# A change to a kernel

A Trainium2 kernel in raw Bass. Each change is traced through the code before it is run; then its result is given, and at the end why.

## The inputs

From the reference program:

~~~python
kernel_name = 'mk_seq_postln_d1_jaxref_r8_557d6e'
~~~

The reference program's inputs, by name, type and shape:

~~~text
L0_attn_x: float32 [8, 512, 128]
L0_attn_Wq: float32 [128, 128]
L0_attn_Wk: float32 [128, 64]
L0_attn_Wv: float32 [128, 64]
L0_attn_Wo: float32 [128, 128]
L0_attn_lambda_q1: float32 [4]
L0_attn_lambda_k1: float32 [4]
L0_attn_lambda_q2: float32 [4]
L0_attn_lambda_k2: float32 [4]
L0_attn_rms_w: float32 [8]
L0_ffn_router_w: float32 [128, 8]
L0_ffn_router_b: float32 [8]
L0_ffn_w1: float32 [8, 128, 1024]
L0_ffn_w2: float32 [8, 512, 128]
~~~

## The kernel

This version passes the check below. Parts that the changes do not touch are left out, as marked.

~~~python
import math
from contextlib import ExitStack
import numpy as np
import concourse.bass as bass
from concourse import mybir
F32 = mybir.dt.float32
BF16 = mybir.dt.bfloat16
U32 = mybir.dt.uint32
I32 = mybir.dt.int32
ALU = mybir.AluOpType
ACT = mybir.ActivationFunctionType
AX = mybir.AxisListType
B, T, E = 8, 512, 128
P = 128
H, KVH = 16, 8
HD = E // H // 2
NI = T // P
NX = 8
FFN = 512
NF = FFN // P
LAMBDA_INIT = 0.8 - 0.6 * math.exp(-0.3 * 12)
RMS_EPS, LN_EPS = 1e-6, 1e-5
MASKED = -1e30
BIG = 3e38
MINUS_ONES = float(np.uint32(0xBF80BF80).view(np.float32))
Q_PART = [0, 0, 0, 1, 1, 2]
K_PART = [0, 1, 2, 0, 1, 0]
TERMS = len(Q_PART)
L = 64
NB = T // L
KROWS = TERMS * HD
MAXROWS = 3
VW = 2 * HD + 1
SUPER = KVH // 2
NS = B * SUPER
CH = [0, 8, 1, 7, 2, 6, 3, 5, 4]
NC = len(CH)
NU = 2 * NC
LAG = 2
PHASES = NS + LAG
# ... lines 41 to 51 stand in the diff
NSLOT = B * T // SLOT + NX - 1
NTILE = B * T // P
PAD = T + SLOT
REGION = B * T + PAD
GROUP_BATCH = [B - 3, B - 2, B - 1]
FULL = [-((NX * (SLOT - 1) - T * (b + 1)) // SLOT) for b in GROUP_BATCH[:2]]
COUNT = [FULL[0], FULL[1] - FULL[0], NSLOT - FULL[1]]
FIRST = [0, FULL[0], FULL[1]]
BLOCKS = B * T // P + NX - 1 - 2 * FULL[1]
SHORT = 2 * COUNT[2] - BLOCKS
PAIRS = COUNT[2] - SHORT
ORDER = list(range(COUNT[2]))
COLUMN = list(range(FIRST[2])) + [FIRST[2] + i for i in ORDER]
WIDE = [2] * FIRST[2] + [2 if i < PAIRS else 1 for i in ORDER]
def before(j, steps):
    return sum(steps(i) for i in range(j))
def ln_before(j):
    return before(j, lambda i: 2 + 3 * WIDE[i])
def norm_before(j):
    return before(j, lambda i: WIDE[i])
def roots_before(j):
    return before(j, lambda i: 1 + WIDE[i])
def outs_before(j, par):
    return before(j, lambda i: 16 * WIDE[i] if i % 2 == par else 0)
SORTED_ROWS = NX * REGION + PAD
RING = 4
# ... lines 78 to 95 stand in the diff
    for b in range(B - 1):
        for name, (lag, first, steps) in JOBS.items():
            if b == B - 3 and name == "place":
                first = 8
            if b == B - 2 and name in JOBS_SHORT:
                lag, first = JOBS_SHORT[name]
                if (SUPER * b + lag, first) == (g, u):
                    for k in range(steps):
                        yield name, b, k
            else:
                k = (g - SUPER * b - lag) * NU + u - first
                if 0 <= k < steps:
                    yield name, b, k
def chain_at(name, g, t):
    for b in range(B - 1):
        lag, slot = {B - 3: CHAIN_GROUP, B - 2: CHAIN_SHORT}.get(b, CHAIN)[name]
        if (SUPER * b + lag, slot) == (g, t):
            return b
    return None
def uses(g, t):
    found = []
    for slot, name, lag in PAIR_USES:
        if slot == t and 0 <= g - lag < NS and (name, g - lag) not in TAIL_NO:
            found.append((name, g - lag))
    for slot, name, lag in BATCH_USES:
        b = (g - lag) // SUPER
        if slot == t and (g - lag) % SUPER == 0 and 1 <= b < B:
            found.append((name, b))
    for name in CHAIN_USES:
        b = chain_at(name, g, t)
# ... lines 126 to 128 left out
def rings():
    nat, st, nat_out, st_out = {}, {}, 0, 0
    nat_at, st_at = [], []
    for g in range(PHASES):
        for t in range(NC):
            if g < NS:
# ... lines 135 to 138 left out
            if 0 <= g - LAG < NS:
                for u in (2 * t, 2 * t + 1):
                    st["exp", g - LAG, u] = len(st_at)
# ... lines 142 to 155 left out
def build(nc, xT, x, wq, wv, wo, lam, rms, router_w, router_b, w12, c_rope, c_sign, c_ident, c_mask, c_tri, c_iota,
          c_rows, c_pad, out):
    with ExitStack() as ctx:
# ... lines 159 to 162 left out
        def sem(name):
            return ctx.enter_context(nc.semaphore(name))
        qk_parts = nc.dram_tensor("qk_parts", (B, 2, TERMS, HD // 2, 2, SUPER * 2, 4, T), BF16).ap()
        max_rows = nc.dram_tensor("max_rows", (NS, 2, 3, 2, 2, NB, L), BF16).ap()
# ... lines 167 to 183 left out
        lam_d = sb("lam_d", [P, 4])
# ... lines 185 to 191 left out
        xr = sb("xr", [P, 4, T])
        rot = sb("rot", [P, 2, T])
# ... lines 194 to 230 left out
        BT = [P, NI, NX]
        logit = sb("logit", BT)
        less = sb("less", BT)
        chance = sb("chance", BT)
# ... lines 235 to 284 left out
        xr_flat = xr[:, :, :].rearrange("p i t -> p (i t)")
        xs = xr_flat[:, 0:XS].rearrange("p (n a d) -> p n a d", n=RING, a=SLOT // P)
        xst = xr_flat[:, XS:XS + 2 * SLOT].rearrange("p (n t) -> p n t", n=2)
        w_slots = [wbuf[:, n, :] for n in range(RING)] + \
                  [work[:, 3 * FFN * n:3 * FFN * n + 3 * FFN] for n in range(WRING - RING)]
        sa = sb("sa", [P, NF, SLOT])
        u_s = sb("u_s", [P, 2, NF, SLOT])
        ymix, ynorm = (sb(name, [P, 2, SLOT // P, E]) for name in ("ymix", "ynorm"))
        bst2 = sb("bst2", [P, SLOT // P, 6])
        bag2 = sb("bag2", [P, 2, SLOT // P, 2])
        var2 = sb("var2", [P, 2, SLOT // P])
        rstd2 = sb("rstd2", [P, 2, SLOT // P])
        shift2 = sb("shift2", [P, 2, SLOT // P])
        banks = [bank(f"bank{i}") for i in range(8)]
        nat_b, st_b, pv_b = banks[0:3], banks[3:7], banks[7]
        s_wq = sem("s_wq")
        s_wv = sem("s_wv")
        s_bits = sem("s_bits")
        s_sign = sem("s_sign")
        s_rope = sem("s_rope")
        s_spread = sem("s_spread")
        s_early = sem("s_early")
        s_rows = sem("s_rows")
        s_const = sem("s_const")
        s_kminus = sem("s_kminus")
        s_xt = sem("s_xt")
        s_xn = sem("s_xn")
        s_half = sem("s_half")
        s_mzero = sem("s_mzero")
        s_vzero = sem("s_vzero")
        s_lam = sem("s_lam")
        s_lexp = sem("s_lexp")
        s_won = sem("s_won")
        s_first = sem("s_first")
        s_xr = sem("s_xr")
        s_swap = sem("s_swap")
        s_rot = sem("s_rot")
        s_split = [sem("s_split_q"), sem("s_split_k")]
        s_written = [sem("s_written_q"), sem("s_written_k")]
        s_vaug = sem("s_vaug")
        s_qd = [sem(f"s_qd{i}") for i in range(SUPER)]
        s_kd = [sem(f"s_kd{i}") for i in range(SUPER)]
        s_nat = sem("s_nat")
        s_nfree = sem("s_nfree")
        s_mt = sem("s_mt")
        s_msp = sem("s_msp")
        s_mw = sem("s_mw")
        s_mrow = [sem(f"s_mrow{i}") for i in range(SUPER)]
        s_st = sem("s_st")
        s_sfree = sem("s_sfree")
        s_pv = sem("s_pv")
        s_ot = sem("s_ot")
        s_low = sem("s_low")
        s_floor = sem("s_floor")
        s_post = sem("s_post")
        s_rstd = sem("s_rstd")
        s_ss = sem("s_ss")
        s_sum = sem("s_sum")
        s_newton = sem("s_newton")
        s_bn = sem("s_bn")
        s_x1 = sem("s_x1")
        s_tail = sem("s_tail")
        s_tfree = sem("s_tfree")
        s_zero = sem("s_zero")
        s_rt = sem("s_rt")
        s_rexp = sem("s_rexp")
        s_total = sem("s_total")
        s_pos = sem("s_pos")
        s_group = sem("s_group")
# ... lines 354 to 375 left out
        def wait(eng, s, n):
            if not isinstance(n, int) or n > 0:
                eng.wait_ge(s, n)
# ... lines 379 to 409 left out
        consts = [(ident[:, :], c_ident), (wo_s[:, :], wo),
# ... lines 411 to 418 left out
        def rotated(bn, a):
            return 6 * (bn - 1) + 3 * a
        def write_part(eng, bn, a, only, done=None):
            wait(eng, s_split[a], 4 * bn + PART_DONE[only])
            for term, part in TERMS_OF[a]:
                if part == only:
                    eng.dma_start(qk_parts[bn, a, term].rearrange("d f x w t -> (d f x w) t"),
                                  parts[:, a, part, :]).then_inc(done or s_written[a], 16)
        def write_parts(eng, bn, a):
            for part in range(len(PART_DONE)):
                write_part(eng, bn, a, part)
        def group_of(s, r):
            return L * (s % SUPER // 2) + L // 2 * r
        def load_rows(eng, dst, s, a, done):
            for r in range(2):
                lo = group_of(s, r)
                eng.dma_start(dst[lo:lo + KROWS, s % 2].rearrange("p v j t -> p (v j t)"),
                              qk_parts[s // SUPER, a, :, :, :, 2 * (s % SUPER) + r].rearrange("m d f w t -> (m d f) (w t)"))\
                    .then_inc(done, 16)
        STORED = 16 * TERMS
        EARLY = 16 * K_PART.count(0)
        def written(a, batches):
            return STORED * batches - (EARLY if a and batches else 0)
        LOADED = 16 * 2
        MAXED = 16 * 2
        @block.sync
        def _(sp):
            def max_out(s):
                wait(sp, s_sfree, ST_OUT[ST_NO["turn_max", s]])
                for j in range(2):
                    sp.dma_start(max_rows[s, :, :, :, j].rearrange("r k v q l -> (r k v) q l"),
                                 mturn[:, L * j:L * j + L]).then_inc(s_mw, 16)
            def max_in(s):
                wait(sp, s_mw, 32 * (s + 1))
                for r in range(2):
                    lo = group_of(s, r) + KROWS
                    sp.dma_start(qd[lo:lo + MAXROWS, s % 2].rearrange("p v j t -> p (v j t)"),
                                 max_rows[s, r].rearrange("k v j q l -> k (v j q l)")).then_inc(s_mrow[s % SUPER], 16)
            sp.dma_start(xt_s[:, :], xT[:, 0]).then_inc(s_xt, 16)
            def swap(bn, a):
                wait(sp, s_sfree, ST_OUT[ST_NO["qk"[a], bn]])
                for half in range(2):
                    lo, other = P // 2 * half, P // 2 * (1 - half)
                    sp.dma_start(xr[lo:lo + P // 2, 2 * a + 1, :], rot[other:other + P // 2, a, :]).then_inc(s_swap, 16)
            def operands(s):
                b, q = s // SUPER, s % SUPER
                if s >= SUPER:
                    wait(sp, s_st, ST_NO["exp", s - SUPER, NU - 1] + 1)
                for a, dst, done in ((1, kd, s_kd), (0, qd, s_qd)):
                    if s or a:
                        wait(sp, s_written[a], written(a, b + 1))
                        load_rows(sp, dst, s, a, done[q])
            sp.dma_start(bits[:, :, :], c_mask).then_inc(s_bits, 16)
            write_parts(sp, 0, 0)
            write_part(sp, 0, 1, 2)
            sp.wait_ge(s_kminus, 1)
            sp.wait_ge(s_early, EARLY)
            operands(0)
            sp.wait_ge(s_first, 3)
            sp.dma_start(xt_s[:, :], xT[:, 1]).then_inc(s_xt, 16)
            for g in range(PHASES):
                if g == 2:
# ... lines 481 to 492 stand in the diff
                        write_parts(sp, batch_of(g, a - 3), a)
                b = batch_of(g, -2)
                if b and b + 1 < B:
                    wait(sp, s_sfree, ST_OUT[ST_NO["v", b]])
                    sp.dma_start(xt_s[:, :], xT[:, b + 1]).then_inc(s_xt, 16)
                for b in range(B - 1):
                    if g == SUPER * b + (CHAIN_SHORT if b == B - 2 else CHAIN)["wo"][0] + 1:
                        emptied(sp, "wo", b)
                        sp.dma_start(xn[:, :, :], x[(b + 1) * T:(b + 2) * T, :].rearrange("(i p) d -> p i d", p=P))\
                            .then_inc(s_xn, 16)
            def weights(j):
                if j in FIRST:
                    sp.wait_ge(s_es, FIRST.index(j) + 1)
                if j == RING:
                    sp.wait_ge(s_pv, NPV * NS)
                wait(sp, s_y, j - WRING + 1)
                c = COLUMN[j]
                row = sp.value_load(es_i[0:1, c:c + 1], min_val=0, max_val=(NX - 1) * P)
                sp.dma_start(w_slots[j % WRING], w12[bass.ds(row, P), :]).then_inc(s_wg[j % WRING], 16)
            AHEAD = {RING: list(range(RING, FIRST[2])), FIRST[2]: [FIRST[2]]}
            BEHIND, k = {}, FIRST[2] + 1
            for j in range(FIRST[2], NSLOT):
                BEHIND[j] = list(range(k, min(k + 1 + (j - FIRST[2]) % 2, NSLOT, j + WRING)))
                k += len(BEHIND[j])
            for j in range(RING):
                weights(j)
            wait(sp, s_rot, rotated(B, 0))
            for j in range(NSLOT):
                if j == RING:
                    sp.wait_ge(s_pad, 1)
# ... lines 523 to 545 left out
        def _(pe):
# ... lines 547 to 550 left out
            def mask(bk, lo, h, wide, table, first, step, cols, start):
                for c in range(2):
                    pe.matmul(bk[L * c:L * c + L, :].rearrange("p (n t) -> p n t", t=L)[:, first:first + step * (wide - 1) + 1:step, cols],
                              unit_h[lo:lo + L // 2, h, :], table[lo:lo + L // 2, h, 0:wide, cols],
                              start=start, stop=True, skip_group_check=not start)
            def nat_mask(s, u):
                i = CH[u // 2]
                bk, lo = nat_bank(s, u), group_of(s, u % 2)
                first, step, wide = (NB - 1 - i, i, 2) if 0 < i < NB else (NB - 1, 1, 1)
                mask(bk, lo, 0, wide, mask_h, first, step, slice(0, L), True)
                mask(bk, lo, 1, wide, mask_h, first, step, slice(L // 2, L), False)
            def nat_part(s, u, second):
                i = CH[u // 2]
                bk, lo, wa = nat_bank(s, u), group_of(s, u % 2), L * (NB - i)
                n, cols, keys = (i - 1, slice(wa, T), T - wa) if second else (NB - 1 - i, slice(0, wa), wa)
                for c in range(2):
                    m = pe.matmul(bk[L * c:L * c + L, cols], qd[lo:lo + KROWS, s % 2, second, c, L * n:L * n + L],
                                  kd[lo:lo + KROWS, s % 2, second, c, 0:keys],
                                  start=False, stop=True, skip_group_check=True)
                return m
            def st_mask(s, u):
                i = CH[u // 2]
                bk, lo = st_bank(s, u), group_of(s, 1 - u % 2)
                step, wide = (NB - i, 2) if 0 < i < NB else (NB, 1)
                mask(bk, lo, 1, wide, turned_h, 0, step, slice(0, L), True)
                mask(bk, lo, 0, wide, turned_h, 0, step, slice(0, L // 2), False)
            def st_part(s, u, second):
                i = CH[u // 2]
                bk, lo, wa = st_bank(s, u), group_of(s, 1 - u % 2), L * (NB - i)
                n, cols, queries = (NB - i, slice(wa, T), slice(wa, T)) if second else (i, slice(0, wa), slice(L * i, T))
                for c in range(2):
                    m = pe.matmul(bk[L * c:L * c + L, cols],
                                  kd[lo:lo + KROWS + MAXROWS, s % 2, second, c, L * n:L * n + L],
                                  qd[lo:lo + KROWS + MAXROWS, s % 2, second, c, queries],
                                  start=False, stop=True, skip_group_check=True)
                return m
            def scores(g, u):
                i = CH[u // 2]
                has_nat, has_st = g < NS, 0 <= g - LAG < NS
# ... lines 590 to 595 left out
                if has_st:
                    s = g - LAG
# ... lines 598 to 602 left out
                for second in order:
# ... lines 604 to 607 left out
                    if has_st:
                        m = st_part(g - LAG, u, second)
                        if second == order[-1]:
                            m.then_inc(s_st, 1)
            def pv(s, piece):
                kv, vb = 2 * (s % SUPER), (s // SUPER) % 2
                step, lo, hi = PIECES[piece]
                of = STEPS[step]
                wait(pe, s_sfree, ST_OUT[ST_NO["exp", s, 2 * max(of) + 1]])
                if piece == 0:
# ... lines 618 to 620 left out
                for v in range(2):
                    pos = of[v]
                    kb = CH[pos] if v == 0 else NB - CH[pos]
                    for r in range(2):
                        t = 2 * v + r
                        back = L * kb if v == 0 else 0
                        m = pe.matmul(pv_b[32 * t:32 * t + 32, lo:hi], v_aug[:, vb, kv + v, kb, :],
                                      prob[:, pos, r, lo - back:hi - back],
                                      start=piece == 0, stop=True, skip_group_check=True)
                m.then_inc(s_pv, 1)
            def project_first(a, bk):
                wait(pe, s_xr, 2)
                for c in range(4):
                    lo, f = 32 * c, c % 2
                    pe.matmul(bk[lo:lo + 32, :], wq_s[:, 2 * a, lo:lo + 32], xr[:, 2 * f, :], start=True, stop=False)
                wait(pe, s_xr, 4)
                wait(pe, s_sign, 16 + a + 1)
                for c in range(4):
                    lo, f = 32 * c, c % 2
                    m = pe.matmul(bk[lo:lo + 32, :], wq_s[:, 2 * a + 1, lo:lo + 32], xr[:, 2 * f + 1, :], start=False,
# ... lines 641 to 646 left out
            def use(name, n):
# ... lines 648 to 654 left out
                if name == "turn_max":
# ... lines 656 to 658 left out
                elif name == "turn_ot":
# ... lines 660 to 663 left out
                elif name == "turn_attn":
# ... lines 665 to 668 left out
                elif name == "wo":
                    pe.wait_ge(s_won, 1)
                    emptied(pe, "turn_attn", n)
# ... lines 672 to 674 left out
                elif name == "turn_x1":
# ... lines 676 to 678 left out
                elif name == "router":
                    emptied(pe, "turn_x1", n)
# ... lines 681 to 684 left out
                elif name == "rank":
# ... lines 686 to 721 left out
            for g in range(PHASES):
                for t in range(NC):
# ... lines 724 to 727 left out
                    if g < len(WARM):
                        warm(sum(WARM[g][t:t + 1]))
                    if 0 <= g - LAG < NS:
                        for piece in PV_AT.get(t, []):
                            pv(g - LAG, piece)
                    if 0 <= g - LAG - 1 < NS:
                        for piece in PV_TAIL_AT.get(t, []):
                            pv(g - LAG - 1, piece)
            def turn_x(j):
                k, n = j // RING, j % RING
                if j == 0:
                    wait(pe, s_sfree, ST_OUT[-1])
                wait(pe, s_xs[n], 16 * (k + 1))
                wait(pe, s_xst, j)
                for a in range(WIDE[j]):
                    m = pe.transpose(banks[4][:, a * P:(a + 1) * P], xs[:, n, a, 0:E], ident[:, :])
                m.then_inc(s_xturn, 1)
            def hidden(j, between=None):
                k, n = j // RING, j % RING
                if j == 0:
                    wait(pe, s_nfree, NAT_OUT[-1])
                wait(pe, s_xst, j + 1)
                wait(pe, s_wg[j % WRING], 16 * (j // WRING + 1))
                for f in range(NF):
                    wait(pe, s_u, NF * (j - 1) + f + 1)
                    for h in range(2):
                        m = pe.matmul(banks[f][:, h * SLOT:h * SLOT + P * WIDE[j]],
                                      w_slots[j % WRING][:, h * FFN + f * P:h * FFN + (f + 1) * P], xst[:, n % 2, 0:P * WIDE[j]],
                                      start=h == 0, stop=True, skip_group_check=h == 1)
                    m.then_inc(s_h, 1)
                    if between and between[0] == f:
                        use(between[1], B - 1)
            def down(j):
                n = j % RING
                wait(pe, s_u, NF * (j + 1))
                if j >= 2:
                    wait(pe, s_ln, ln_before(j - 2) + 1 + WIDE[j - 2])
                for a in range(WIDE[j]):
                    for f in range(NF):
                        m = pe.matmul(banks[5 + n % 2][:, a * P:(a + 1) * P],
                                      u_s[:, n % 2, f, a * P:(a + 1) * P],
# ... lines 769 to 775 stand in the diff
            hidden(0)
            turn_x(1)
            hidden(1)
            turn_x(2)
            down(0)
            use("turn_attn", B - 1)
            hidden(2, (0, "wo"))
            turn_x(3)
            down(1)
            use("turn_x1", B - 1)
            hidden(3, (0, "router"))
            use("rank", B - 1)
            turn_x(4)
            down(2)
            hidden(4)
            turn_x(5)
            down(3)
            hidden(5)
            turn_x(6)
            down(4)
            hidden(6)
            turn_x(7)
            down(5)
            for j in range(FIRST[2], NSLOT):
                hidden(j)
                if j + 1 < NSLOT:
                    turn_x(j + 1)
                down(j - 1)
            down(NSLOT - 1)
        @block.scalar
        def _(act):
# ... lines 807 to 810 left out
            def exp(s, u):
# ... lines 812 to 814 left out
                if s:
                    piece = max(n for n in range(NPV) if pos in STEPS[PIECES[n][0]])
                    wait(act, s_pv, NPV * (s - 1) + piece + 1)
                nc.scalar.activation(prob[:, pos, r, :], st_b[no % ST_RING][:, :], ACT.Exp,
                                     scale=HD ** -0.5).then_inc(s_sfree, 1)
            def take_v(src, bn, done):
                for j in range(2):
                    for h in range(2):
                        nc.scalar.activation(v_aug[L * j:L * j + L, bn % 2, :, h:NB:2, VW * j:VW * j + 2 * HD],
# ... lines 824 to 826 left out
            def take(name, n):
# ... lines 828 to 835 left out
                if name == "turn_max":
                    wait(act, s_mw, 32 * n)
                    dst, src = mturn[:, :], bk[0:96, 0:P // 2].bitcast(BF16)
                elif name == "turn_ot":
# ... lines 840 to 844 left out
                elif name == "turn_attn":
                    if n:
                        emptied(act, "wo", n - 1)
                    dst, src = dt_s[:, :], bk[:, :]
                elif name in "qk":
                    a = "qk".index(name)
                    wait(act, s_split[a], 4 * n)
                    dst, src = rot[:, a, :], bk[:, :]
                else:
                    if n:
                        emptied(act, "router", n - 1)
                    dst, src = x1t[:, :], bk[:, :]
                nc.scalar.activation(dst, src, ACT.Copy).then_inc(free, 1)
            def chances(b):
                wait(act, s_rt, RT_STEPS * b + 2)
                wait(act, s_rt, RT_STEPS * (b - 1) + 9)
                nc.scalar.activation(chance[:, :, :].rearrange("p i e -> p (i e)"),
                                     less[:, :, :].rearrange("p i e -> p (i e)"), ACT.Exp).then_inc(s_rexp, 1)
            def take_ot(s):
                wait(act, s_pv, NPV * (s + 1))
                nc.scalar.activation(ot[:, :], pv_b[:, :], ACT.Copy).then_inc(s_ot, 1)
            def part(a, k):
                if k == 0:
                    wait(act, s_first, a + 1)
                wait(act, s_split[a], 2 * k)
                nc.scalar.activation(parts[:, a, k, :], (banks[a][:, :], rest[:, a, :])[k], ACT.Copy)\
                    .then_inc(s_split[a], 1)
            for i in range(2):
                wait(act, s_spread, 4 + i + 1)
                nc.scalar.activation(rope[:, i, :], banks[ROPE_BANK[4 + i]][:, :], ACT.Copy).then_inc(s_rows, 1)
            for a in range(2):
                for k in range(2):
                    part(a, k)
            write_part(act, 0, 1, 1)
            act.wait_ge(s_first, 3)
            act.wait_ge(s_vzero, 3)
            take_v(banks[4], 0, s_vaug)
            wait(act, s_written[0], STORED)
            load_rows(act, qd, 0, 0, s_qd[0])
            act.wait_ge(s_qd[0], LOADED)
# ... lines 885 to 895 stand in the diff
                        exp(g - LAG, 2 * t + 1)
                    for name, n in uses(g, t):
                        take(name, n)
# ... lines 899 to 904 stand in the diff
                wait(act, s_outs[n % 2], outs_before(j, j % 2))
                for a in range(WIDE[j]):
                    nc.scalar.activation(ynorm[:, n % 2, a, :], ymix[:, n % 2, a, :], ACT.Identity,
                                         bias=shift2[:, n % 2, a:a + 1],
                                         scale=rstd2[:, n % 2, a:a + 1]).then_inc(s_norm, 1)
            def take_x(j):
                wait(act, s_xturn, j + 1)
                wait(act, s_h, NF * (j - 1))
                nc.scalar.copy(xst[:, j % 2, 0:P * WIDE[j]], banks[4][:, 0:P * WIDE[j]]).then_inc(s_xst, 1)
            def silu(j):
                for f in range(NF):
                    if (j, f) == (3, 2):
                        normalise(0)
                    if (j, f) == (3, NF - 1):
                        chances(B - 1)
                    wait(act, s_h, NF * j + f + 1)
                    wait(act, s_u, NF * (j - 1) + f + 1)
                    nc.scalar.activation(sa[:, f, 0:P * WIDE[j]], banks[f][:, 0:P * WIDE[j]], ACT.Silu).then_inc(s_silu, 1)
            take_ot(NS - 1)
            take("turn_ot", NS - 1)
            silu(0)
            take_x(1)
            silu(1)
            take_x(2)
            take("turn_attn", B - 1)
            silu(2)
            take_x(3)
            take("turn_x1", B - 1)
            silu(3)
            silu(4)
            take_x(5)
            normalise(1)
            silu(5)
            take_x(6)
            normalise(2)
            for j in range(6, 9):
                silu(j)
                normalise(j - 3)
            normalise(6)
            for j in range(9, NSLOT):
                silu(j)
                normalise(j - 2)
        @block.gpsimd
        def _(pool):
            pool.memset(half[:, :], -0.5).then_inc(s_half, 1)
            pool.memset(kd[:, :, :, :, :].rearrange("p n v j t -> p (n v j t)").bitcast(F32), MINUS_ONES)\
                .then_inc(s_kminus, 1)
            pool.memset(v_aug[:, :, :, :, :].rearrange("p b k n v -> p (b k n v)"), 0.0).then_inc(s_vzero, 1)
            for j in range(2):
                pool.wait_ge(s_vzero, j + 1)
                pool.memset(v_aug[L * j:L * j + L, :, :, :, VW * j + 2 * HD:VW * j + VW]
                            .rearrange("p b k n v -> p (b k n) v"), 1.0).then_inc(s_vzero, 1)
            def rotate(bn, a):
                n = rotated(bn, a)
                wait(pool, s_sfree, ST_OUT[ST_NO["qk"[a], bn]])
                nc.gpsimd.tensor_tensor(xr[:, 2 * a, :], rot[:, a, :], rope[:, 0, :], ALU.mult).then_inc(s_rot, 1)
                wait(pool, s_swap, 32 * (2 * (bn - 1) + a + 1))
                nc.gpsimd.tensor_tensor(xr[:, 2 * a + 1, :], xr[:, 2 * a + 1, :], rope[:, 1, :], ALU.mult).then_inc(s_rot, 1)
                wait(pool, s_rot, n + 2)
                nc.gpsimd.tensor_tensor(rot[:, a, :], xr[:, 2 * a, :], xr[:, 2 * a + 1, :], ALU.add).then_inc(s_rot, 1)
            def split(bn, a, k):
                wait(pool, s_split[a], 4 * bn + k)
                if k == 0:
                    wait(pool, s_rot, rotated(bn, a) + 3)
                if k != 1:
                    wait(pool, s_written[a], written(a, bn))
                if a and k == 0 and bn == 1:
                    pool.wait_ge(s_early, EARLY)
                if k == 0:
                    m = nc.gpsimd.tensor_copy(parts[:, a, 0, :], rot[:, a, :])
                elif k == 1:
                    m = nc.gpsimd.tensor_tensor(rest[:, a, :], rot[:, a, :], parts[:, a, 0, :], ALU.subtract)
                elif k == 2:
                    m = nc.gpsimd.tensor_copy(parts[:, a, 1, :], rest[:, a, :])
                else:
                    m = nc.gpsimd.tensor_tensor(parts[:, a, 2, :], rest[:, a, :], parts[:, a, 1, :], ALU.subtract)
                m.then_inc(s_split[a], 1)
            def split_max(s):
                src = mt[:, s % 2, :, :, :].rearrange("p r v q -> p r (v q)")
                n = 4 * s
                wait(pool, s_mt, 2 * (s + 1))
                if s:
                    wait(pool, s_sfree, ST_OUT[ST_NO["turn_max", s - 1]])
                nc.gpsimd.tensor_copy(msplit[:, :, 0, :], src).then_inc(s_msp, 1)
                wait(pool, s_msp, n + 1)
                nc.gpsimd.tensor_tensor(mrest[:, :, :], src, msplit[:, :, 0, :], ALU.subtract).then_inc(s_msp, 1)
                wait(pool, s_msp, n + 2)
                nc.gpsimd.tensor_copy(msplit[:, :, 1, :], mrest[:, :, :]).then_inc(s_msp, 1)
                wait(pool, s_msp, n + 3)
                nc.gpsimd.tensor_tensor(msplit[:, :, 2, :], mrest[:, :, :], msplit[:, :, 1, :], ALU.subtract)\
# ... lines 995 to 998 left out
            def over_total(b):
                emptied(pool, "turn_ot", SUPER * b + SUPER - 1)
                if b == 0:
                    pool.wait_ge(s_lam, 3)
# ... lines 1003 to 1046 left out
            def rms_norm(b):
                wait(pool, s_newton, NEWTON * (b + 1))
                wait(pool, s_post, 4 * b + 3)
                if b:
                    wait(pool, s_sfree, ST_OUT[ST_NO["turn_attn", b - 1]])
# ... lines 1052 to 1067 left out
            def sort(b):
# ... lines 1069 to 1082 left out
            for g in range(PHASES):
                for t in range(NC):
                    if t == 0 and 0 <= g - 1 < NS:
# ... lines 1086 to 1109 left out
                    b = chain_at("norm", g, t)
                    if b is not None:
                        layer_norm(b)
                    b = chain_at("sort", g, t)
                    if b is not None:
                        sort(b)
# ... lines 1116 to 1139 left out
            sort(B - 1)
# ... lines 1141 to 1147 left out
                scatter(j - 1)
            scatter(LAST - 1)
            spread(NSLOT - 2)
            spread(NSLOT - 1)
            scatter(NSLOT - 2)
            scatter(NSLOT - 1)
        @block.vector
        def _(dve):
            V = nc.vector
            V.memset(cnt[:, 0, :], 0.0).then_inc(s_zero, 1)
            V.memset(last[:, NX:NX + 1], 0.0).then_inc(s_zero, 1)
            V.memset(row0[:, NX:NX + 1], float(NX * REGION)).then_inc(s_mzero, 1)
            V.memset(row02[:, :, NX:NX + 1], float(NX * REGION)).then_inc(s_mzero, 1)
            def first_rest(a, k):
                wait(dve, s_split[a], 2 * k + 1)
                src, dst = ((banks[a][:, :], rest[:, a, :]), (rest[:, a, :], parts[:, a, 2, :]))[k]
                V.tensor_tensor(dst, src, parts[:, a, k, :], ALU.subtract).then_inc(s_split[a], 1)
            dve.wait_ge(s_xt, 16)
            for a in range(2):
                for n in (2 * a, 2 * a + 1):
                    dve.wait_ge(s_spread, n + 1)
                    V.tensor_tensor(xr[:, ROPE_ORDER[n], :], xt_s[:, :], banks[ROPE_BANK[n]][:, :], ALU.mult)\
                        .then_inc(s_xr, 1)
                if a == 0:
                    dve.wait_ge(s_sign, 16)
                    dve.wait_ge(s_wq, 16)
                V.tensor_tensor(wq_s[:, 2 * a + 1, :], wq_s[:, 2 * a + 1, :], sign[:, :], ALU.mult)\
                    .then_inc(s_sign, 1)
            V.memset(mr[:, :, :, :, :].rearrange("p a r i n -> p (a r i n)"), -BIG).then_inc(s_mzero, 1)
            for a in range(2):
# ... lines 1178 to 1188 stand in the diff
                V.tensor_scalar(rms_c[:, :], rms_s[:, :], (1.0 - LAMBDA_INIT) * math.sqrt(2 * HD), None, ALU.mult)\
                    .then_inc(s_lam, 1)
                dve.wait_ge(s_lam, 4)
                V.tensor_scalar(wo_n[:, :], wo_s[:, :], rms_c[:, 0:1], None, ALU.mult).then_inc(s_won, 1)
                V.tensor_copy(x1_all[:, :, E + 1].bitcast(U32), io_token).then_inc(s_zero, 1)
            def first_guess(b, k):
                n = NEWTON * b
                if k == 0:
                    wait(dve, s_ss, b + 1)
                    wait(dve, s_newton, n)
                    V.tensor_scalar(nv[:, :], ss[:, :], -0.5, None, ALU.mult).then_inc(s_newton, 1)
                elif k == 1:
                    V.tensor_scalar(nint[:, :], ss[:, :].bitcast(I32), 1, None, ALU.logical_shift_right)\
                        .then_inc(s_newton, 1)
                else:
                    wait(dve, s_newton, n + 2)
                    V.tensor_scalar(rinv[:, :].bitcast(I32), nint[:, :], -1.0, float(0x5F3759DF), ALU.mult, ALU.add)\
                        .then_inc(s_newton, 1)
            def row_max(s, u):
                no, i = NAT_NO["max", s, u], CH[u // 2]
                if u < 2:
                    wait(dve, s_mt, 2 * (s - 1))
                wait(dve, s_nat, no + 1)
                V.tensor_reduce(mr[:, s % 2, u % 2, i, i:i + NB],
                                nat_b[no % NAT_RING][:, :].rearrange("p (n t) -> p n t", t=L), AX.X, ALU.max)\
                    .then_inc(s_nfree, 1)
            def pair_max(s):
                wait(dve, s_nfree, NAT_OUT[NAT_NO["max", s, NU - 1]])
                wait(dve, s_msp, 4 * (s - 2) + 2)
                V.tensor_reduce(mt[:, s % 2, :, 0, ::-1], mr[:, s % 2, :, 0:NB, 0:NB], AX.X, ALU.max).then_inc(s_mt, 1)
                V.tensor_reduce(mt[:, s % 2, :, 1, :], mr[:, s % 2, :, 1:NC, NB:2 * NB], AX.X, ALU.max).then_inc(s_mt, 1)
            def take(name, n):
# ... lines 1221 to 1224 left out
                if name == "wo":
# ... lines 1226 to 1229 left out
                elif name == "router":
# ... lines 1231 to 1238 left out
            def stats(b, k):
                if k < NI:
                    emptied(dve, "wo", b)
# ... lines 1242 to 1248 left out
            def choose(b, k):
                n, new = RT_STEPS * b, chosen[:, b % 2, :, :]
                wait(dve, s_rt, n + k)
                if k == 0:
                    emptied(dve, "router", b)
# ... lines 1254 to 1272 left out
            def chance_of(b, k):
                wait(dve, s_rt, RT_STEPS * b + 8 + k)
                if k == 0:
                    wait(dve, s_rexp, b + 1)
                    V.tensor_reduce(rsum[:, :], chance[:, :, :], AX.X, ALU.add).then_inc(s_rt, 1)
                else:
                    V.reciprocal(x1_all[:, NI * b:NI * b + NI, E], rsum[:, :]).then_inc(s_rt, 1)
            def place_of(b, k):
                wait(dve, s_rt, RT_STEPS * b + 10 + k)
                if k == 0:
                    emptied(dve, "rank", b)
# ... lines 1284 to 1291 left out
            def job(name, b, k):
                if name == "guess":
                    first_guess(b, k)
                elif name == "stats":
                    stats(b, k)
                elif name == "choose":
                    choose(b, k)
                elif name == "chance":
# ... lines 1300 to 1371 left out
                V.scalar_tensor_tensor(row02[:, 0, 0:NX], moved[:, :], -float(SLOT), io_region, ALU.mult, ALU.add)
                step(V.scalar_tensor_tensor(row02[:, 1, 0:NX], blocks[:, 0, :], float(SLOT), io_region, ALU.mult, ALU.add))
                step(V.tensor_tensor(drow2[:, :, :], row02[:, :, 1:NX + 1], row02[:, :, 0:NX], ALU.subtract))
                step(V.tensor_tensor(pm2[:, :, :, :], past2[:, :, :, :], over(drow2[:, :, :], by_slot, 2), ALU.mult))
                step(V.tensor_reduce(base2[:, :, :], pm2[:, :, :, :], AX.X, ALU.add))
                V.scalar_tensor_tensor(base_f[:, 0:n], base2[:, 0, :], row02[:, 0, 0:1], io_off[:, 0:n], ALU.add, ALU.add)
                step(V.tensor_scalar(sums2[:, 0:n], base2[:, 1, :], row02[:, 1, 0:1], float(NX * REGION), ALU.add, ALU.min))
                step(V.tensor_tensor(base_f[:, 0:n], base_f[:, 0:n], sums2[:, 0:n], ALU.min))
                V.tensor_copy(base_i[:, j0:j0 + n], base_f[:, 0:n]).then_inc(s_base, 1)
            def valid_rows():
                n = COUNT[2]
                per, lanes = [P, n, NX], [P, n, SLOT // P]
                step(V.tensor_tensor(last[:, 0:NX], io_region, total[:, 2, :], ALU.add))
                step(V.tensor_tensor(dlast[:, :], last[:, 1:NX + 1], last[:, 0:NX], ALU.subtract))
                step(V.tensor_tensor(pm[:, 0:n, :], past[:, 0:n, :], over(dlast[:, :], per, 1), ALU.mult))
                step(V.tensor_reduce(sums[:, 0:n], pm[:, 0:n, :], AX.X, ALU.add))
                step(V.scalar_tensor_tensor(sums2[:, 0:n], sums[:, 0:n], last[:, 0:1], base_f[:, 0:n],
                                            ALU.add, ALU.subtract))
                V.tensor_tensor(valid[:, :, :], over(io_lane, lanes, 1), over(sums2[:, 0:n], lanes, 2), ALU.is_lt)\
                    .then_inc(s_valid, 1)
            dve.wait_ge(s_mzero, 3)
            for g in range(PHASES):
                for u in range(NU):
                    if g < NS:
                        row_max(g, u)
                    if u % 2:
                        for name, n in uses(g, u // 2):
                            take(name, n)
                    for name, b, k in jobs_at(g, u):
                        job(name, b, k)
# ... lines 1402 to 1407 stand in the diff
            heads = at[:, :, :].rearrange("p (n j) v -> p n j v", j=2)
            per_head = [P, NH, 2 * HD]
            def last_difference():
                emptied(dve, "turn_ot", NS - 1)
                wait(dve, s_post, 4 * b7)
                V.tensor_tensor(heads[:, :, 0, :], values[:, :, 0, 0:2 * HD], over(values[:, :, 1, 2 * HD], per_head, 2),
                                ALU.mult).then_inc(s_low, 1)
                V.scalar_tensor_tensor(heads[:, :, 1, :], values[:, :, 1, 0:2 * HD], lam_n[:, 0:1],
                                       over(values[:, :, 0, 2 * HD], per_head, 2), ALU.mult, ALU.mult).then_inc(s_post, 1)
                wait(dve, s_floor, 3 * b7)
                V.tensor_tensor(both[:, :], values[:, :, 0, 2 * HD], values[:, :, 1, 2 * HD], ALU.mult)\
                    .then_inc(s_floor, 1)
                wait(dve, s_low, 2 * b7 + 1)
                wait(dve, s_post, 4 * b7 + 1)
                V.tensor_tensor(dif[:, :, :], heads[:, :, 0, :], heads[:, :, 1, :], ALU.add).then_inc(s_post, 1)
                wait(dve, s_floor, 3 * b7 + 1)
                V.scalar_tensor_tensor(floor[:, :], both[:, :], FLOOR, both[:, :], ALU.mult, ALU.mult)\
                    .then_inc(s_floor, 1)
                wait(dve, s_post, 4 * b7 + 2)
                V.tensor_tensor(sq[:, :, :], dif[:, :, :], dif[:, :, :], ALU.mult).then_inc(s_post, 1)
            def last_sum():
                wait(dve, s_post, 4 * b7 + 3)
                wait(dve, s_newton, NEWTON * b7)
                V.tensor_reduce(ss[:, :], sq[:, :, :], AX.X, ALU.add).then_inc(s_ss, 1)
            def last_rms():
                m = NEWTON * b7
                wait(dve, s_ss, B)
                wait(dve, s_floor, 3 * b7 + 2)
                V.scalar_tensor_tensor(ss[:, :], ss[:, :], 1.0, floor[:, :], ALU.mult, ALU.add).then_inc(s_ss, 1)
                wait(dve, s_ss, B + 1)
# ... lines 1438 to 1453 left out
                emptied(dve, "turn_attn", b7 - 1)
# ... lines 1455 to 1510 left out
            take("wo", b7)
            for k in range(JOBS["stats"][2]):
                stats(b7, k)
# ... lines 1514 to 1519 left out
            take("router", b7)
            for k in range(JOBS["choose"][2]):
                choose(b7, k)
            gate(3, (0, 1, 2))
            take_x(4)
            take("rank", b7)
            for k in range(JOBS["chance"][2]):
                chance_of(b7, k)
            for k in range(JOBS["place"][2]):
# ... lines 1529 to 1548 left out
def kernel(L0_attn_x, L0_attn_Wq, L0_attn_Wk, L0_attn_Wv, L0_attn_Wo, L0_attn_lambda_q1, L0_attn_lambda_k1,
# ... lines 1550 to 1574 left out
    before = (np.arange(P)[:, None] < np.arange(P)[None, :]).astype(f)
# ... lines 1576 to 1592 left out
    arrays = {
        "xT": x.T.reshape(P, B, T), "x": x, "wq": np.stack([Wq[:, q_col], Wq[:, q_swap], Wk[:, k_col], Wk[:, k_swap]], 1),
        "wv": np.asarray(L0_attn_Wv), "wo": np.asarray(L0_attn_Wo),
# ... lines 1596 to 1616 left out
~~~

## The check

Each version is built for the chip and then run in the instruction-level simulator with its race detector on. The run must end, and the outputs must be finite and agree with the reference within bounds. A version can fail by a data race, a semaphore race, a deadlock, NaN or inf, wrong values, a read of memory that it has not written, or a refusal by the build. The simulator fills memory that was never written with NaN and refuses most reads of bytes that still belong to an earlier tile.

## Change 1, to the kernel above

~~~diff
--- before.py
+++ after.py
@@ -41,11 +41,11 @@
 STEPS = [(0, 1), (2, 3), (3, 2), (4, 5), (5, 4), (6, 7), (7, 6), (8, 8)]
 PIECES = [(0, 0, 256), (0, 256, T), (2, 448, T), (1, 64, 288), (1, 288, T), (4, 384, T), (3, 128, T), (5, 192, T),
           (6, 320, T), (7, 256, T)]
-PV_AT = {3: [0], 5: [1, 2], 6: [3], 7: [4, 5], 8: [6]}
-PV_TAIL_AT = {0: [7], 1: [8, 9]}
+PV_AT = {4: [0], 6: [1, 2], 7: [3], 8: [4, 5]}
+PV_TAIL_AT = {0: [6], 1: [7], 2: [8, 9]}
 NPV = len(PIECES)
 WARM_WAIT = 46
-WARM = [[3, 3, 0, 3, 3, 3, 3, 3, 5], [3, 3, 0, 3, 3, 3, 3, 3, 3], [3, 3, 1]]
+WARM = [[3, 3, 3, 0, 3, 3, 3, 3, 5], [3, 3, 3, 0, 3, 3, 3, 3, 3], [3, 3, 2, 1]]
 NEWTON = 15
 FLOOR = 2 * HD * RMS_EPS
 SLOT = 256
@@ -78,18 +78,18 @@
 WRING = 10
 LAST = NSLOT - 2
 XW = E + 2
-PAIR_USES = [(2, "turn_max", 1), (4, "turn_ot", 3)]
-BATCH_USES = [(2, "q", -4), (2, "k", -3), (2, "v", -2)]
+PAIR_USES = [(4, "turn_max", 1), (5, "turn_ot", 3)]
+BATCH_USES = [(3, "q", -4), (3, "k", -3), (3, "v", -2)]
 FOR_DVE = ("wo", "router", "rank")
-CHAIN = {"turn_attn": (8, 6), "wo": (9, 6), "norm": (10, 1), "turn_x1": (10, 6), "router": (11, 2),
-         "chances": (11, 6), "rank": (12, 1), "sort": (12, 3)}
+CHAIN = {"turn_attn": (8, 5), "wo": (9, 5), "norm": (10, 1), "turn_x1": (10, 7), "router": (11, 3),
+         "chances": (11, 7), "rank": (12, 1), "sort": (12, 3)}
 CHAIN_SHORT = {"turn_attn": (8, 2), "wo": (8, 4), "norm": (8, 5), "turn_x1": (9, 1), "router": (9, 3),
                "chances": (9, 4), "rank": (9, 6), "sort": (9, 7)}
 CHAIN_USES = ["turn_attn", "wo", "turn_x1", "router", "rank"]
 TAIL = [("turn_ot", NS - 1)] + [(name, B - 1) for name in CHAIN_USES]
 TAIL_NO = {use: n for n, use in enumerate(TAIL)}
 CHAIN_GROUP = {**CHAIN, "rank": (12, 2), "sort": (12, 6)}
-JOBS = {"guess": (7, 8, 3), "stats": (9, 14, 6), "choose": (11, 6, 8), "chance": (12, 0, 2),
+JOBS = {"guess": (7, 8, 3), "stats": (9, 16, 6), "choose": (11, 8, 8), "chance": (12, 0, 2),
         "place": (12, 4, 3)}
 JOBS_SHORT = {"stats": (8, 9), "choose": (9, 7), "chance": (9, 12), "place": (9, 13)}
 def jobs_at(g, u):
@@ -481,12 +481,11 @@
                     sp.dma_start(x_sorted[NX * REGION:SORTED_ROWS, :], c_pad).then_inc(s_spare, 16)
                 if g + 1 < NS:
                     operands(g + 1)
-                if 0 <= g - 1 < NS:
-                    max_out(g - 1)
                 for a in range(2):
                     if batch_of(g, a - 4):
                         swap(batch_of(g, a - 4), a)
                 if 0 <= g - 1 < NS:
+                    max_out(g - 1)
                     max_in(g - 1)
                 for a in range(2):
                     if batch_of(g, a - 3):
@@ -769,7 +768,7 @@
                                       w_slots[j % WRING][:, 2 * FFN + f * P:2 * FFN + (f + 1) * P],
                                       start=f == 0, stop=f == NF - 1)
                 m.then_inc(s_y, 1)
-            for piece in (7, 8, 9):
+            for piece in (6, 7, 8, 9):
                 pv(NS - 1, piece)
             use("turn_ot", NS - 1)
             turn_x(0)
@@ -885,11 +884,9 @@
             for dst, src in consts:
                 nc.scalar.dma_start(dst, src).then_inc(s_const, 16)
             nc.scalar.dma_start(xn[:, :, :], x[0:T, :].rearrange("(i p) d -> p i d", p=P)).then_inc(s_xn, 16)
-            act.wait_ge(s_lam, 2)
-            nc.scalar.activation(lam_d[:, 2:4], lam_d[:, 0:2], ACT.Exp).then_inc(s_lexp, 1)
             for g in range(PHASES):
                 for t in range(NC):
-                    if t == 2 and 0 <= g - LAG - 1 < NS:
+                    if t == 3 and 0 <= g - LAG - 1 < NS:
                         take_ot(g - LAG - 1)
                     if 0 <= g - LAG < NS:
                         exp(g - LAG, 2 * t)
@@ -899,6 +896,9 @@
                     b = chain_at("chances", g, t)
                     if b is not None:
                         chances(b)
+                if g == 0:
+                    act.wait_ge(s_lam, 2)
+                    nc.scalar.activation(lam_d[:, 2:4], lam_d[:, 0:2], ACT.Exp).then_inc(s_lexp, 1)
             def normalise(j):
                 n = j % RING
                 wait(act, s_rs2, roots_before(j + 1))
@@ -1178,11 +1178,12 @@
                 for k in range(2):
                     first_rest(a, k)
             NH = NI * KVH * 2
-            def head_constants():
+            def lambda_sums():
                 dve.wait_ge(s_const, ALL_CONST)
                 V.tensor_tensor(lam_p[:, :, :], lam_s[:, 0:4:2, :], lam_s[:, 1:4:2, :], ALU.mult).then_inc(s_lam, 1)
                 dve.wait_ge(s_lam, 1)
                 V.tensor_reduce(lam_d[:, 0:2], lam_p[:, :, :], AX.X, ALU.add).then_inc(s_lam, 1)
+            def head_constants():
                 dve.wait_ge(s_lexp, 1)
                 V.tensor_scalar(lam_n[:, :], lam_d[:, 3:4], lam_d[:, 2:3], -LAMBDA_INIT, ALU.subtract, ALU.add)\
                     .then_inc(s_lam, 1)
@@ -1402,6 +1403,8 @@
                 if g < NS:
                     pair_max(g)
                 if g == 0:
+                    lambda_sums()
+                if g == 1:
                     head_constants()
             b7 = B - 1
             values = on_s[:, :, :, :, :].rearrange("p i k r (j v) -> p (i k r) j v", v=VW)
~~~

### Trace

1. The hunks, in diff order.
- `PV_AT`/`PV_TAIL_AT`: pv pieces move one slot later, and piece 6 goes to the tail (bank `pv_b`, `s_pv`). `WARM` moves its zero and gains a slot in phase 2.
- `PAIR_USES`, `BATCH_USES`, `CHAIN`, `JOBS`: turn_max 2→4, turn_ot 4→5, q/k/v 2→3, attention and router chain slots, `stats` 14→16, `choose` 6→8 (rings `nat_b`, `st_b`).
- SP: `max_out` goes behind `swap` (`s_sfree`, `s_mw`, `s_swap`).
- PE epilogue: piece 6 is added for `NS - 1`.
- ACT: the lambda Exp moves to the end of phase 0; `take_ot` moves to slot 3.
- DVE: `head_constants` is split, with its second half at the end of phase 1 (`s_lam`, `s_lexp`, `s_won`, `s_zero`).

2. Is every pv piece issued exactly once per s? The old lists hold 0..6 plus 7,8,9. The new ones hold 0,1,2,3,4,5 plus 6,7,8,9: ten again, which agrees with `NPV`. Phases run 0..33. Phase 2 gives s=0 pieces 0..5; phase 3 gives its 6..9. Phase 33 gives s=31 pieces 0..5 and s=30 the tail. The epilogue then gives s=31 `(6, 7, 8, 9)`. The order on PE is still 0 to 9, so `s_pv` = 10s+n+1 still names piece n.

3. Do pieces wait for exps that cannot come? Piece 5 has step 4, `(5, 4)`, so it needs exp u=11 of s, issued by ACT at slot 5; it runs at slot 8. Pieces 1 and 2 at slot 6 need u=3 and u=7. Piece 3 at slot 7 needs pos 3, and piece 4 the same. Tail pieces need up to u=17 of the previous phase. All are behind them in slot order.

4. Can `exp` reuse `prob` too soon or hang? `wait(act, s_pv, NPV * (s - 1) + piece + 1)` takes the highest piece touching pos. For pos 0,1 that is piece 1; for 2,3 piece 4; for 4,5 piece 6; for 6,7 piece 8; for 8 piece 9. In a middle phase, pos 4 at slot 4 waits for tail piece 6, which PE issues at slot 0. Positions 6 to 8 wait for pieces issued at slot 2. The formula is derived from the table, so safety follows the move, and each provider comes earlier.

5. `take_ot(s-1)` at ACT slot 3 waits for `NPV * s` increments; the last two pieces come at PE slot 2. PE needs st banks for slots 0 to 2, freed by exps that ACT does before slot 3. Piece 0 of the next s starts in PE slot 4 and overwrites columns of `pv_b`; its guard against the copy is in lines 618-620, not printed. ACT reaches `take_ot` at slot 3 without needing PE slot 4, so no cycle forms. Each relation is the old one plus one slot.

6. Does q/k/v at slot 3 disturb `v_aug`? `take_v` for batch b writes half b%2 in phase 4b-2. The last reader of that half is s=4b-5, whose tail is in phase 4b-2, now reaching slot 2. With v left at slot 2, PE would issue the v projection before pieces 8 and 9. At slot 3 the projection follows them, and the Trainium skill's TensorE page says MATMULs start and complete in program order, so waiting for the projection covers those reads. ACT has also passed `take_ot` at slot 3. Closed.

7. SP order. `swap` waits for q or k, now at slot 3; `max_out` waits for turn_max, now at slot 4. The new SP order follows this. `max_in(g-1)` still follows `max_out(g-1)` and waits 32(s+1) on `s_mw`. The rows are used by st scores in phase g+1. ACT's turn_max(n) waits 32n, given by the previous phase's `max_out`. No chain turns back.

8. The turn_max input: `split_max(g-1)` stands in Pool slot 0 of phase g, and waits for the preceding turn_max to be emptied, at slot 4 of phase g-1. Both precede PE slot 4 of phase g.

9. The chain for middle b. turn_ot of s=4b+3 is at phase 4b+6 slot 5; `guess` comes at 4b+7, u=8; turn_attn at 4b+8 slot 5; wo at 4b+9 slot 5, taken by DVE at u=11; `stats` from u=16 runs through phase 4b+10 u=3; Pool norm at (10,1) can wait for u=3, since row_max there needs only PE slot 1. turn_x1 is at (10,7), router at (11,3), taken at u=7; `choose` runs u=8..15; ACT `chances` at slot 7 needs two `s_rt` steps, u=9. `chance` starts at phase 12 u=0, after `choose` ended at 15. rank stays at slot 1, place at u=4.

10. Could Pool block turn_attn at slot 5? Phase 4b+8 is a q phase. Pool's `rotate` needs q at slot 3 and `swap`, and `sort` of the preceding batch at slot 3 needs place at u=6. All lie before slot 5. The placement of `rms_norm` and `over_total` is in lines 1086-1109, not printed; nothing printed makes them wait for a PE slot past 5 in that phase.

11. The short chain for b=6 is unchanged: turn_attn in phase 32 slot 2 needs turn_ot(27), phase 30 slot 5, two phases earlier. The wo take at phase 32 u=9 comes before `stats` at the same u, because takes precede jobs. b=5 ends with rank at phase 32 slot 2 and place at u=8, consistent.

12. Ring order: PE, ACT and DVE all read `uses(g, t)`, and the ring tables are printed as built from the same phase and slot loops, so turn_ot before turn_attn at slot 5 holds on both sides.

13. Lambda. DVE ends phase 0 with `lambda_sums`, `s_lam` 1 then 2. ACT waits for 2 at the end of phase 0, runs Exp, raises `s_lexp`. DVE waits for it at the end of phase 1. Does DVE's phase 1 need ACT stuck there? ACT is released by DVE's phase 0 end, which needs nat scores, PE's phase 0 and the `s_const` DMAs that ACT issues before its loop; the takes it needs precede ACT's wait. `s_lam` cannot reach 3 before `s_lexp`, so no early pass. `lam_n`'s first printed consumer, `over_total(0)`, waits for `s_lam` 3 in a later phase, and wo waits for `s_won`, first at phase 9. The token column's `s_zero` increment stays after both vector memsets.

14. `WARM` in phase 2 covers slots 0..3, before piece 0 at slot 4; its body is not printed, but the pairing with the first pv is kept.

15. Weighing: no fault was reached. The riskiest access is ACT's rewriting of `v_aug` beside tail pieces now at slot 2, closed by the v use at slot 3 on in-order PE. The remaining doubt lies in Pool's unprinted slots. The forecast is a pass.

Verdict before the run: it passes the check (chance of passing: 88 in 100).

### Result

The version failed with a semaphore race.

~~~text
SemaphoreRace: SP (I-88) increments semaphore 120:s_swap from 32 to 48 and is not ordered after Pool (I-16981)'s wait for it >= 32, which can be met by SP (I-79) (incremented it to 16), SP (I-80) (incremented it to 32) and also by SP (I-80) (incremented it to 32) and this update: on hardware the wait may pass after either.
~~~

## Trying a fix

`swap(1, 0)` in phase 0 issues I-79 and I-80, raising `s_swap` to 16 and 32. Pool's wait for 32 is in `rotate(1, 0)`. I-88 is the first DMA of `swap(1, 1)` in phase 1. It waits only for k's `s_sfree` count, which implies neither Pool's wait nor the completion of both DMAs. Before the change turn_max was taken ahead of k in slot 2, so k's count also covered `split_max(0)` and, likely, the `rotate(1, 0)` in front of it on Pool. Now `PAIR_USES` puts turn_max in slot 4, behind k in slot 3, and `max_out` no longer precedes `swap`. SP can learn that the previous rotation passed its wait. That rotation's second multiply brings `s_rot` to `rotated(bn, a) - 1`; waiting for it inside `swap` covers every batch and keeps the new order.

~~~diff
--- before.py
+++ after.py
@@ -458,4 +458,5 @@
             def swap(bn, a):
                 wait(sp, s_sfree, ST_OUT[ST_NO["qk"[a], bn]])
+                wait(sp, s_rot, rotated(bn, a) - 1)
                 for half in range(2):
                     lo, other = P // 2 * half, P // 2 * (1 - half)
~~~

For k of batch 1 the wait is for 2, reached only after Pool passed 32 on `s_swap`; the first swap skips it. The third `s_rot` step follows Pool's own wait for the same count, so the new wait should not race. A deadlock would need Pool to require later SP work before `rotate(bn, 0)`; its slot is unprinted but likely lies a phase earlier. Another ordering lost through the moved turn_max remains possible. Chance of passing: 82 in 100.

The patched version passed the check.

The pass confirms that the added `s_rot` wait closes the reported race; the patched version was not run on a chip. It cures the fault and keeps all of the change. It adds an order: k's swap, and the SP work behind it, waits for q's second multiply, and q's swap of the next batch waits for k's. A wait in `swap` for the earlier `s_swap` count is another place. That `rotate(1, 0)` precedes `split_max(0)` stays a guess at left-out lines.

## Why change 1 failed

An increment outside a wait's count is safe when ordered after the wait, or after the increments counted. I-88 was ordered after neither, as the message reports. The Trainium skill's DMA page gives the mechanism: with two DMAs in flight on one semaphore, the later one's increments can let a wait for the earlier one pass early, observed on trn2. Formerly both `max_out` ahead of `swap` and turn_max ahead of k likely gave that order, through left-out PE lines. A chip could multiply stale q rows of `xr`; possible, not certain.

The trace in hindsight. Step 7 went wrong. It took the moved `max_out` as a question of deadlock only and ended "No chain turns back." It did not ask what `wait(sp, s_sfree, ST_OUT[ST_NO["turn_max", s]])` had been ordering for the lines now ahead of it. It also read slots 3 and 4 only as a reason for the new SP order, and missed that turn_max had come before k at slot 2.

The printed code shows the danger. `swap` raises `s_swap` for both values of `a`, and `rotate` compares it with 32 for q and 64 for k of batch 1. Step 1 even listed `s_swap` for this hunk, yet no later step counted it. The patched version adds to `swap` the link to Pool's progress that step 7 should have looked for.

Steps 2 and 4 hold, but neither bears on `s_swap`. Step 15 named `v_aug` as the riskiest place, and its forecast of a pass was false.

To carry over. When a change moves a DMA ahead of a wait on its issuing engine, or moves the work that the remaining waits before it cover, list every semaphore that the DMA raises. For each wait on a lower count, check that the increment is still ordered after that wait or after the increments it counts, above all where two streams share the semaphore.
